# A change to a kernel

A Trainium2 kernel in raw Bass. Each change is traced through the code before it is run; then its result is given, and at the end why.

## The inputs

From the reference program:

~~~python
kernel_name = 'mk_gnn_preln_d4_gnn_r32_7e534f'
~~~

The reference program's inputs, by name, type and shape:

~~~text
x: float32 [3125, 128]
src: int32 [50000]
dst: int32 [50000]
edge_attr_32: float32 [50000, 32]
edge_attr_64: float32 [50000, 64]
edge_type_5: int32 [50000]
node_type_3: int32 [3125]
L0_gnn_We: float32 [3, 64, 128]
L0_gnn_be: float32 [3, 128]
L0_gnn_W1: float32 [3, 128, 128]
L0_gnn_b1: float32 [3, 128]
L0_gnn_W2: float32 [3, 128, 128]
L0_gnn_b2: float32 [3, 128]
L0_gnn_gamma: float32 [3, 128]
L0_gnn_beta: float32 [3, 128]
L1_gnn_WQ: float32 [5, 128, 128]
L1_gnn_WK: float32 [5, 128, 128]
L1_gnn_WV: float32 [5, 128, 128]
L1_gnn_a_vec: float32 [256]
L2_gnn_W_Q: float32 [3, 8, 16, 16]
L2_gnn_W_K: float32 [3, 8, 16, 16]
L2_gnn_W_V: float32 [3, 8, 16, 16]
L2_gnn_W_edge: float32 [5, 8, 16, 16]
L2_gnn_mu: float32 [8, 5]
L2_gnn_W_out: float32 [128, 128]
L2_gnn_b_out: float32 [128]
L2_gnn_ln1_g: float32 [128]
L2_gnn_ln1_b: float32 [128]
L2_gnn_W1: float32 [128, 512]
L2_gnn_b1: float32 [512]
L2_gnn_W2: float32 [512, 128]
L2_gnn_b2: float32 [128]
L2_gnn_ln2_g: float32 [128]
L2_gnn_ln2_b: float32 [128]
L3_gnn_W1: float32 [128, 288]
L3_gnn_b1: float32 [128]
L3_gnn_W2: float32 [128, 128]
L3_gnn_b2: float32 [128]
L3_gnn_Wu: float32 [128, 128]
L3_gnn_bu: float32 [128]
L3_gnn_gamma: float32 [128]
L3_gnn_beta: float32 [128]
~~~

## The kernel

This version passes the check below. Parts that the changes do not touch are left out, as marked.

~~~python
from contextlib import ExitStack
import numpy as np
import concourse.bass as bass
from concourse import mybir
F32 = mybir.dt.float32
I32 = mybir.dt.int32
BF16 = mybir.dt.bfloat16
U8 = mybir.dt.uint8
ALU = mybir.AluOpType
ACT = mybir.ActivationFunctionType
DVE, PE = mybir.EngineType.DVE, mybir.EngineType.PE
AX = mybir.AxisListType.X
P = 128
N, E, D = 3125, 50000, 128
NBLK = (N + P - 1) // P
NPAD = NBLK * P
LASTROWS = N - (NBLK - 1) * P
EA, EB = 64, 32
NREL, NTYPE, NHEAD = 5, 3, 8
HD = D // NHEAD
# ... lines 21 to 23 left out
NT = -(-((E + NBLK * (P - 1)) // P) // (2 * B)) * 2 * B
# ... lines 25 to 32 left out
G = 400
NG = NPAD // G
# ... lines 35 to 37 left out
T1W = D + 4
EAB = EA + EB
# ... lines 40 to 46 stand in the diff
BIG = 1e30
def build(nc, a, out):
    ctx = ExitStack()
    with ctx:
        def sb(name, shape, dt=F32):
            return ctx.enter_context(nc.sbuf_tensor(name, shape, dt))
        def sem(name):
            return ctx.enter_context(nc.semaphore(name))
# ... lines 55 to 63 left out
        tab2 = dram("table_keys_values", [NPAD * NREL, 2 * D])
        tab3 = dram("table_msg", [NPAD, D])
        ident = sb("ident", [P, P])
# ... lines 67 to 74 left out
        score = sb("score", [P, NT * NHEAD])
        X = sb("X", [P, NBLK, D])
        HA = sb("HA", [P, NBLK * (D + W2N)])
        H, AG = HA[:, 0:NPAD].rearrange("p (b d) -> p b d", b=NBLK), HA[:, NPAD:NBLK * (D + W2N)]
        MX = sb("MX", [P, NBLK, NHEAD])
# ... lines 80 to 83 left out
        TY = sb("TY", [P, NT, NREL], BF16)
# ... lines 85 to 95 left out
        small = sb("small", [P, 4, 64])
        small2 = sb("small2", [P, 4, 64])
        small3 = sb("small3", [P, 4, 64])
        small4 = sb("small4", [P, 4, 64])
        gm = sb("gm", [P, 4, B, 10])
        rz = sb("rz", [B * NHEAD, 4, P])
        sf = sb("sf", [B * NHEAD, 2, P])
        stat = sb("stat", [P, 4, 32])
        lnst = sb("lnst", [P, NBLK, 6])
        pcol = sb("pcol", [P, 2])
        wt = sb("wt", [P, 1300])
        bc = sb("bc", [P, 4, D])
        col = sb("col", [P, 16])
        b2row = sb("b2row", [1, D])
        ps = ctx.enter_context(nc.psum_tensor("ps", [P, 8, 512], F32))
        aren = arena[:, :]
        T = [aren[:, i * NPAD:(i + 1) * NPAD] for i in range(5)]
        slotr = sb("slotr", [P, 2, SC], I32)
        joined = sem("joined")
        dve_ch = sem("dve_chain")
        pn_full, pn_free = sem("node_psum_full"), sem("node_psum_free")
        ln_var, ln_std = sem("variance_ready"), sem("deviation_ready")
# ... lines 118 to 149 stand in the diff
        class Join:
            def __init__(self, eng):
                self.eng, self.n = eng, 0
            def to(self, stage):
                upto = STAGES.index(stage) + 1
                assert upto > self.n, stage
                while self.n < upto:
                    self.n += 1
                    self.eng.drain()
                    self.eng.sem_inc(joined, 1)
                    self.eng.wait_ge(joined, 5 * self.n)
        class Chain:
            def __init__(self, eng, s):
                self.eng, self.s, self.n, self.base = eng, s, 0, 0
            def __call__(self, ins):
                self.n += 1
                ins.then_inc(self.s, 1)
                self.eng.wait_ge(self.s, self.base + self.n)
# ... lines 168 to 204 left out
        def run(eng, stages, of=0, head=0):
# ... lines 206 to 278 left out
        XL = AG[:, 0:NPAD].rearrange("p (b d) -> p b d", b=NBLK)
        Qn = XL
# ... lines 281 to 304 left out
        drow = ear[:, :, :].rearrange("p a c -> p (a c)").bitcast(BF16).rearrange("p (s c) -> p s c", s=4)
        junk = msg[:, 0:2].rearrange("p h j w -> p h j w")[:, :, :, 0:NCODE]
# ... lines 307 to 319 stand in the diff
        oN, nrow = (ohT[:, h].rearrange("p b d -> p (b d)").bitcast(BF16).rearrange("p (u c) -> p u c", u=2) for h in range(2))
        NP = [T[3 + i // 2][:, i % 2 * (NPAD // 2):(i % 2 + 1) * (NPAD // 2)].bitcast(BF16).rearrange("p (b d) -> p b d", b=NBLK) for i in range(3)]
# ... lines 322 to 328 stand in the diff
        densum = psf[:, NPAD:NPAD + NBLK * NHEAD].rearrange("p (b g) -> p b g", b=NBLK)
        in_w = {}
# ... lines 331 to 333 left out
        hid_at, out_at, back_at, xt_at = ([GRP + l * (2 * NG + 2 * GRP) + o for l in range(3)] for o in (0, NG, 2 * NG, 2 * NG + GRP))
        hid_done, scaled_act, xt_done = ([GRP + l * (NG + NA + GRP) + o for l in range(3)] for o in (0, NG, NG + NA))
        FULL0, FREE0 = xt_at[2] + GRP, xt_done[2]
        cent_at = [l * (2 * NBLK - NA) for l in range(3)]
# ... lines 338 to 343 stand in the diff
            return slice(z * 512, min(NPAD, z * 512 + 512)), min(512, NPAD - z * 512)
        HID_BANK, OUT_BANK = (7, 0, 1, 2), (3, 4, 5, 6)
        def blocks_scaled(eng, n, l):
            eng.wait_ge(pn_free, scaled_act[l] + min(n, NA))
            if n > NA:
                eng.wait_ge(cent, scaled_dve[l] + n - NA)
        def per_block(v):
            return v.unsqueeze(2).to_broadcast([P, NBLK, D])
# ... lines 352 to 355 left out
        def _(sp):
            join = Join(sp)
            w = [0]
            def load(dst, src, **how):
                w[0] += 16
                sp.dma_start(dst, src, **how).then_inc(w_in, 16)
            def landed():
                sp.wait_ge(w_in, w[0])
# ... lines 364 to 454 left out
            for b in range(NBLK):
                sp.wait_ge(rows_rdy, b + 1)
# ... lines 457 to 459 left out
            for k in range(NB):
                sp.wait_ge(qa.gath[k % 4], 16 * B * (k // 4 + 1))
                if k >= 4:
                    sp.wait_ge(rel_out[k % 4], 16 * (k // 4))
                sp.dma_start(vals[k], vdeep[:, k % DEEP].rearrange("p j d -> p (j d)")).then_inc(rel_out[k % 4], 16)
            sp.wait_ge(dve_made, gm_set)
            for h in range(NHEAD):
                s = slice(h * HD, (h + 1) * HD)
# ... lines 468 to 492 stand in the diff
            join.to("tr_values")
# ... lines 494 to 621 left out
        def _(dve):
# ... lines 623 to 626 left out
            def tt(o, x, y, op):
                return V.tensor_tensor(o, x, y, op)
            def norm(src, dst, relu=False, gb=False):
                for _ in norm_parts(src, dst, relu, gb):
                    pass
# ... lines 632 to 835 left out
            def feature_sums():
                dve.wait_ge(bn_done, NBLK * (norms[0] + 1))
                m0, v0, m1, v1 = (lnst[:, :, c] for c in (1, 2, 4, 5))
                mean, var, gap = (stat[:, q, 0:NBLK] for q in (0, 1, 2))
                ch(tt(mean, m0, m1, ALU.add))
                ch(tt(gap, m0, m1, ALU.subtract))
                ch(tt(var, v0, v1, ALU.add))
                ch(tt(gap, gap, gap, ALU.mult))
                ch(V.scalar_tensor_tensor(var, gap, D / 4, var, ALU.mult, ALU.add))
                ch(V.tensor_scalar(var, var, 1.0 / D, LN_EPS, ALU.mult, ALU.add))
                norms[0] += 1
                dve.sem_inc(ln_var, 1)
                ch(V.tensor_scalar(mean, mean, 0.5, None, ALU.mult))
            def inverse_deviation():
                dve.wait_ge(ln_std, norms[0])
                ch(V.reciprocal(stat[:, 3, 0:NBLK], stat[:, 2, 0:NBLK]))
                dve.sem_inc(rstd_set, 1)
# ... lines 853 to 889 left out
            def rel_features():
# ... lines 891 to 902 left out
                for z in range(GRP):
                    at, n = turned_group(z)
# ... lines 905 to 919 left out
            def split(parts, src, rest):
                ch(V.tensor_copy(parts[0], src))
                ch(tt(rest, src, parts[0], ALU.subtract))
                ch(V.tensor_copy(parts[1], rest))
                ch(tt(parts[2], rest, parts[1], ALU.subtract))
# ... lines 925 to 956 left out
            dve.sem_inc(dve_made, 1)
            ch(V.memset(FR[:, 0:1], 0.0))
            dve.wait_ge(pe_made, sc_turned)
# ... lines 960 to 965 left out
            dve.sem_inc(dve_made, 1)
            dve.wait_ge(act_made, seg_exp)
# ... lines 968 to 971 left out
            dve.sem_inc(dve_made, 1)
# ... lines 973 to 978 stand in the diff
            dve.wait_ge(pe_made, seg_back)
            split([FDP[:, i] for i in range(3)], ps[:, 1:3, 0:NT], FDR)
            for i in range(3):
                for w in range(2):
                    ch(tt(GM[:, :, i, w * NREL:(w + 1) * NREL], TY[:, :, :], FDP[:, i, w, :].unsqueeze(2).to_broadcast([P, NT, NREL]), ALU.mult))
            dve.sem_inc(dve_made, 1)
            def segment_onehots(t):
                if t.late(4):
                    dve.wait_ge(qs2["sums"], t.n - 3)
                tt(ohb[:, t.s4], iota_b[:, :].unsqueeze(1).to_broadcast([P, B, P]),
                   dlb[:, bass.ds(t.k * B, B)].unsqueeze(2).to_broadcast([P, B, P]), ALU.is_equal).then_inc(qs2["onehot"], 1)
# ... lines 990 to 1011 left out
            for b0 in range(0, NBLK, 5):
                _, at = nc.values_load_multi_w_load_instructions(
# ... lines 1014 to 1033 left out
            def pair_logits(t):
# ... lines 1035 to 1037 left out
                got = ps[:, 7, 0:2 * B * 6 * NREL].rearrange("p (j c r) -> p j c r", j=2 * B, c=6)
# ... lines 1039 to 1043 left out
                dve.sem_inc(qa["picked"], 1)
# ... lines 1045 to 1051 left out
                dve.sem_inc(qa["logits"], 1)
# ... lines 1053 to 1056 left out
            def pair_weights(t):
                dve.wait_ge(qa["exp"], t.i + 1)
                if t.late(4):
                    dve.wait_ge(qa["onehot"], t.n - 3)
# ... lines 1061 to 1076 stand in the diff
                dve.wait_ge(resets_in[t.s4], t.u * 16 + 16)
                if t.late(2):
                    dve.wait_ge(qm["back"], t.n - 1)
                V.tensor_tensor_scan(sf[:, t.h, :], rz[:, t.s4, :], ps[0:B * NHEAD, 4 + t.h, 0:P], 0.0, ALU.add, ALU.max).then_inc(qm["scanned"], 1)
            def end_onehots(t):
                if t.late(4):
                    dve.wait_ge(qm["sums"], t.n - 3)
                tt(oh[:, t.s4], iota_n[:, :].unsqueeze(1).to_broadcast([P, B, P]),
                   dl_end[:, bass.ds(t.k * B, B)].unsqueeze(2).to_broadcast([P, B, P]), ALU.is_equal).then_inc(qm["onehot"], 1)
            def max_dst_onehots(t):
# ... lines 1087 to 1090 left out
                V.tensor_scalar(oT[:, t.h, 0], drow[:, t.s4], iota_p, None, ALU.is_equal).then_inc(qm["onehotT"], 1)
            def acc_max(n):
                def body(t):
# ... lines 1094 to 1096 left out
                    got = ps[:, 6 + t.h, 0:B * w].rearrange("p (j c) -> p j c", j=B)
# ... lines 1098 to 1105 left out
                    yield from accumulate(qm, t, into(MX, n), lambda j: cand[:, j, :], ALU.max)
                return body
            def acc_pair(q, agg, w):
                def body(t):
# ... lines 1110 to 1142 stand in the diff
                ch_tr.start(t.k)
                s = small3[:, t.s4, 0:B * NHEAD]
# ... lines 1145 to 1154 left out
                dve.sem_inc(qm["scores"], 1)
# ... lines 1156 to 1225 left out
            dve.sem_inc(dve_made, 1)
            def mp_dst_onehots(t):
# ... lines 1228 to 1231 left out
                V.tensor_scalar(oN[:, t.h], nrow[:, t.h], iota_p, None, ALU.is_equal).then_inc(qp["onehotT"], 1)
            def mp_add(t):
                dve.wait_ge(qp.gath[t.s4], t.u * (16 * B) + 16 * B)
                dve.wait_ge(qp["node"], t.n + 1)
                if t.late(2):
                    dve.wait_ge(qp["relu"], t.n - 1)
# ... lines 1238 to 1246 left out
        def _(act):
            join = Join(act)
            A = nc.scalar
# ... lines 1250 to 1256 stand in the diff
            def turned(dst):
# ... lines 1258 to 1268 stand in the diff
                A.activation(stat[:, 2, 0:NBLK], stat[:, 1, 0:NBLK], ACT.Sqrt).then_inc(ln_std, 1)
            act.wait_ge(cnt_rdy, NBLK + 2)
            for b in range(NBLK):
                A.activation(cum[:, b, :], cum[:, b, :], ACT.Identity, bias=off[0:EP, b:b + 1]).then_inc(moved_by, 1)
            join.to("slots")
            root()
            def relu(q):
                def body(t):
# ... lines 1277 to 1279 left out
                    A.activation(msg[:, t.s4, :, 0:D], mraw[:, t.h], ACT.Relu).then_inc(q["relu"], 1)
                return body
            def attrs_out(t):
# ... lines 1283 to 1285 left out
                A.activation(eato[:, t.h, :], ps[0:EAB, 4, :], ACT.Copy).then_inc(qs["attr_sb"], 1)
                act.wait_ge(qs["attr_sb"], t.n + 1)
                act.dma_start(eat[bass.ds(t.k, 1), :, :].rearrange("a p c -> p (a c)"), eato[:, t.h, :]).then_inc(rout[t.h], 16)
            def copy_rows():
                act.wait_ge(pe_made, rows_turned)
                for w in range(2):
                    A.activation(row16[:, w].rearrange("p g s -> p (g s)"), ps[0:GT, 4 + w, :], ACT.Copy).then_inc(act_made, 1)
                A.activation(keyR, ps[0:GT, 6, :], ACT.Copy).then_inc(act_made, 1)
                act.wait_ge(pe_made, ends_turned)
                A.activation(ENDE, ps[:, 7, 0:NT], ACT.Copy).then_inc(act_made, 1)
            for l in range(3):
                if l == 1:
                    copy_rows()
                if l == 0:
# ... lines 1300 to 1303 left out
                    for z in range(GRP):
                        at, n = turned_group(z)
# ... lines 1306 to 1320 left out
                for z in range(GRP):
                    at, n = turned_group(z)
# ... lines 1323 to 1351 left out
            A.activation(XR, XR, ACT.Exp).then_inc(act_made, 1)
            act.wait_ge(dve_made, comb_in)
            A.activation(NM[:, 0:NREL, :], NM[:, 0:NREL, :], ACT.Exp)
            A.activation(NM[:, 2 * NREL:3 * NREL, :], NM[:, 2 * NREL:3 * NREL, :], ACT.Exp).then_inc(act_made, 1)
            def att_in(t):
                if t.late(4):
                    act.wait_ge(qa["onehotT"], t.n - 3)
                act.dma_start(drow[:, t.s4], slotrow[1:2, bass.ds(t.k * B, B), :].rearrange("w t s -> w (t s)")
                              .to_broadcast([P, B * P])).then_inc(drin[t.s4], 16)
            def att_exp(t):
# ... lines 1362 to 1364 left out
                A.activation(small4[:, t.s4, 2 * B:4 * B], small4[:, t.s4, 0:2 * B], ACT.Exp).then_inc(qa["exp"], 1)
            def weighted_onehots(t):
# ... lines 1367 to 1369 left out
                for j in range(B):
                    ins = A.activation(oh[:, t.s4, j, :], oh[:, t.s4, j, :], ACT.Copy, scale=w[:, j:j + 1])
                ins.then_inc(qa["onehot"], 1)
            def rel_values_back(t):
                act.wait_ge(rel_out[t.s4], t.u * 16 + 16)
                if t.late(4):
# ... lines 1376 to 1384 stand in the diff
                    act.wait_ge(q["turned"], n + 1)
                    if t.has(2):
# ... lines 1387 to 1408 stand in the diff
                if t.late(4):
                    act.wait_ge(qm["sums"], t.n - 3)
                A.activation(gm[:, t.s4, :, 0:NHEAD], ps[:, t.h, 0:B * NHEAD].rearrange("p (j g) -> p j g", j=B), ACT.Copy).then_inc(qm["picked"], 1)
            def max_rows_in(t):
                if t.late(4):
                    act.wait_ge(qm["onehotT"], t.n - 3)
                act.dma_start(drow[:, t.s4], slotrow[1:2, bass.ds(t.k * B, B), :].rearrange("w t s -> w (t s)")
                              .to_broadcast([P, B * P])).then_inc(drin[t.s4], 16)
            run(act, [(7, picked), (0, max_rows_in)])
            join.to("tr_zero")
            def tr_exp(t):
# ... lines 1420 to 1422 left out
                A.activation(msg[:, t.s4, :, D:W2N], small3[:, t.s4, 0:B * NHEAD].rearrange("p (j g) -> p j g", j=B), ACT.Exp).then_inc(qt["exp"], 1)
            def tr_rows_in(t):
                if t.late(4):
                    act.wait_ge(qt["onehotT"], t.n - 3)
                act.dma_start(drow[:, t.s4], slotrow[1:2, bass.ds(t.k * B, B), :].rearrange("w t s -> w (t s)")
                              .to_broadcast([P, B * P])).then_inc(drin[t.s4], 16)
# ... lines 1429 to 1455 left out
            def mp_rows_in(t):
                if t.late(2):
                    act.wait_ge(qp["onehotT"], t.n - 1)
                act.dma_start(nrow[:, t.h], slotrow[1:2, bass.ds(t.k * B, B), :].rearrange("w t s -> w (t s)")
                              .to_broadcast([P, B * P])).then_inc(drin[t.s4], 16)
            run(act, [(0, mp_rows_in), (4, relu(qp))])
            join.to("mp")
# ... lines 1463 to 1472 stand in the diff
            product(T[1], ACT.Relu, col[:, 0:1])
            join.to("mp_updT")
            turned(T[2])
# ... lines 1476 to 1479 left out
        def _(pe):
            join = Join(pe)
            M = nc.tensor
# ... lines 1483 to 1489 stand in the diff
                for g in range((NBLK + 3) // 4):
                    s = group()
                    for j in range(min(4, NBLK - 4 * g)):
                        o = ps[:, s, j * P:(j + 1) * P] if cols is None else ps[0:1, s, j * P:(j + 1) * P]
                        ins = M.transpose(o, src(4 * g + j), ident[:, :])
                    ins.then_inc(pn_full, 1)
            def turn_all(t):
                turn(lambda b: t[:, b, :])
            def product(*terms):
                for g in range(NG):
                    s = group()
                    for n, (w, x) in enumerate(terms):
                        ins = M.matmul(ps[:, s, 0:G], w, x[:, g * G:(g + 1) * G], start=(n == 0), stop=(n == len(terms) - 1))
                    ins.then_inc(pn_full, 1)
# ... lines 1504 to 1651 left out
            def value_products(t):
# ... lines 1653 to 1657 left out
                if b >= 2:
                    pe.wait_ge(rows_rdy, b - 1)
                M.matmul(ps[:, s, :], hb, wt[:, RELW:RELW + 512], start=True, stop=True)
                M.matmul(ps[:, s + 1, 0:D], hb, wt[:, RELW + 512:RELW + NREL * D], start=True, stop=True).then_inc(vt_ps, 1)
            run(pe, [(2, lookups), (0, value_products)], head=HEADK)
            pe.wait_ge(dve_made, sc_set)
            for g in range(NG4):
                ins = M.transpose(ps[0:GT, 0, g * P:(g + 1) * P], S_[:, g * GT:(g + 1) * GT], ident[:, :])
            ins.then_inc(pe_made, 1)
            pe.wait_ge(dve_made, seg_set)
# ... lines 1668 to 1670 left out
            ins.then_inc(pe_made, 1)
            pe.wait_ge(dve_made, gm_set)
            def segment_sums(t):
# ... lines 1674 to 1678 left out
                    ins = M.matmul(ps[:, 3 + t.h, o:o + 9 * NREL], ohb[:, t.s4, j, :],
                                   GM[:, bass.ds(t.k * B + j, 1), :, :].rearrange("p a i c -> p (a i c)"), start=True, stop=True)
# ... lines 1681 to 1690 stand in the diff
                    M.matmul(ps[:, 6, 512 - w:512], iota_b[:, :], KP[:, :, :].rearrange("p i c -> p (i c)")[:, 0:w], start=False, stop=False)
            def att_lookups(t):
# ... lines 1693 to 1708 left out
                ins.then_inc(qa["sums"], 1)
                keep_busy(6, 368)
# ... lines 1711 to 1720 stand in the diff
                    if t.has(2):
                        pe.wait_ge(q["onehotT"], count(t) - 1)
                    for j in range(B):
                        ins = M.transpose(ps[:, t.h, j * P:(j + 1) * P], buf[:, t.s4 % buf.shape[1], j, :], ident[:, :])
                    ins.then_inc(q["turned"], 1)
                return body
            def turn_scores(t):
# ... lines 1728 to 1730 left out
                M.transpose(ps[0:B * NHEAD, 4 + t.h, 0:P], small3[:, t.s4, 0:B * NHEAD], ident[:, :]).then_inc(qm["rows"], 1)
            def turn_maxima(t):
# ... lines 1733 to 1735 left out
                pe.sem_inc(pe_go, 1)
                M.transpose(ps[:, t.h, 0:B * NHEAD], sf[:, t.h, :], ident[0:B * NHEAD, 0:B * NHEAD]).then_inc(qm["back"], 1)
# ... lines 1738 to 1755 left out
            def node_rows(q, rhs, out_of, count, free):
                def body(t):
                    pe.wait_ge(q["onehotT"], count(t) + 1)
                    if t.has(2):
                        pe.wait_ge(q[free], t.n - 1)
# ... lines 1761 to 1765 left out
            def rows_at(v, w):
                return lambda b: v[:, bass.ds(b, 1), 0:w].rearrange("p a w -> p (a w)")
# ... lines 1768 to 1798 stand in the diff
                    pe.wait_ge(qt["picked"], t.n)
                blocks = blocks_of(pe, PE, t)
                for j in range(B):
                    ins = M.matmul(ps[:, 7, j * 3 * NHEAD:(j + 1) * 3 * NHEAD], oT[:, t.h, 0, j * P:(j + 1) * P],
                                   MXP[:, bass.ds(blocks[j], 1), :, :].rearrange("p a i g -> p (a i g)"), start=True, stop=True)
                ins.then_inc(qt["node"], 1)
            def tr_into(t):
                pe.wait_ge(qt["onehot"], t.n + 1)
                pe.wait_ge(qt["messages"], t.n + 1)
                pe.sem_inc(pe_go, 1)
                blocks = blocks_of(pe, PE, t)
                for j in range(B):
                    M.matmul(psf[:, bass.ds(blocks[j] * D, D)], oh[:, t.s4, j, :], msg[:, t.s4, j, 0:D], start=False, stop=False)
                    ins = M.matmul(psf[:, bass.ds(blocks[j] * NHEAD + NPAD, NHEAD)], oh[:, t.s4, j, :], msg[:, t.s4, j, D:W2N],
                                   start=False, stop=False)
                ins.then_inc(qt["sums"], 1)
                keep_busy(9, 176)
# ... lines 1816 to 1823 stand in the diff
            join.to("tr_meanT")
            product((wt[:, 0:D], T[1]))
            join.to("tr_mixT")
# ... lines 1827 to 1840 left out
            for g in range((NBLK + 3) // 4):
# ... lines 1842 to 1845 left out
                ins.then_inc(pn_full, 1)
# ... lines 1847 to 1900 left out
~~~

## The check

Each version is built for the chip and then run in the instruction-level simulator with its race detector on. The run must end, and the outputs must be finite and agree with the reference within bounds. A version can fail by a data race, a semaphore race, a deadlock, NaN or inf, wrong values, a read of memory that it has not written, or a refusal by the build. The simulator fills memory that was never written with NaN and refuses most reads of bytes that still belong to an earlier tile.

## Change 1, to the kernel above

~~~diff
--- before.py
+++ after.py
@@ -40,7 +40,6 @@
 W2N = D + NHEAD
 LN_EPS = 1e-5
 GRP = (NBLK + 3) // 4
-QV_EVACS = 3 * GRP + NG
 NA = 18
 CHUNKS = ((0, 9), (9, 18), (18, NBLK))
 RELW, RELV = 1300 - NREL * D, 1300 - NREL * D - 2 * NREL
@@ -118,32 +117,30 @@
         w_in = sem("weights_in")
         t_out = sem("table_out")
         pool_go, pe_go = (sem(f"{e}_waits_passed") for e in ("pool", "pe"))
-        rows_rdy, vals_rdy = sem("rel_rows_ready"), sem("key_rows_ready")
+        rows_rdy = sem("rel_rows_ready")
         rows_out = [sem(f"rel_rows_out{h}") for h in range(2)]
         keys_out = [sem(f"key_rows_out{h}") for h in range(2)]
         rows_ch = sem("records_chain")
         rank_sem, trs_sem = sem("places_chain"), sem("tr_score_chain")
         bn_done = sem("feature_statistics")
-        outs_set, cent, rstd_set = sem("layer_out_set"), sem("rows_centred"), sem("inverse_deviation_set")
+        outs_set, cent, rstd_set = sem("layer_out_set"), sem("node_rows_set"), sem("inverse_deviation_set")
         resets_in = [sem(f"reset_rows_in{h}") for h in range(4)]
         dve_made, pe_made, act_made = sem("dve_made"), sem("pe_made"), sem("act_made")
-        (x_padded, h_ready, slot_fields, ends_set, ends_taken, relv_set, kq_set, sc_set, seg_in, seg_set, gm_set, comb_in, mr_set, elu_in, node_parts) = range(1, 16)
+        (x_padded, h_ready, slot_fields, ends_set, ends_taken, relv_set, kq_set, sc_set, seg_in, seg_set, gm_set, comb_in, mr_set, node_parts) = range(1, 15)
         (rows_turned, ends_turned, relv_ps, kq_ps, sc_turned, seg_back, rel_sums, tr_sums) = range(1, 9)
-        (dst_rows, src_rows, key_rows, ends_copied, seg_exp, comb_exp, elu_exp) = range(1, 8)
+        (dst_rows, src_rows, key_rows, ends_copied, seg_exp, comb_exp) = range(1, 7)
         rowsd_out = sem("slot_rows_out")
         rel_in = [sem(f"rel_values_in{h}") for h in range(4)]
         rel_out = [sem(f"rel_values_out{h}") for h in range(4)]
         drin = [sem(f"dst_rows_in{h}") for h in range(4)]
         srin = [sem(f"lookup_rows_in{h}") for h in range(4)]
-        kw_ps = sem("key_rows_in_psum")
         values_in = [sem(f"slot_values_in{h}") for h in range(4)]
         values_out = [sem(f"slot_values_out{h}") for h in range(4)]
         weight_set, vt_ps = sem("att_weight_set"), sem("value_rows_in_psum")
         nt_ps, nt_free = sem("node_terms_in_psum"), sem("node_terms_taken")
         STAGES = (["slots", "records"]
-                  + ["rel_vectors", "rel_out"]
-                  + ["tr_clear", "tr_weights", "tr_masked", "tr_T", "tr_keysT", "tr_qv", "tr_keys", "tr_values",
-                     "trA", "tr_zero", "trB", "tr_mean", "tr_meanT", "tr_mixT", "tr_mix", "tr_norm1", "tr_norm1T",
+                  + ["rel_vectors", "tr_values"]
+                  + ["tr_zero", "trB", "tr_mean", "tr_meanT", "tr_mixT", "tr_mix", "tr_norm1", "tr_norm1T",
                      "tr_hiddenT", "tr_ffT", "tr_ff", "tr_out"]
                   + ["mp_weights", "mp_T", "mp_node", "mp_table", "mp", "mp_sumT", "mp_msgT", "mp_updT", "mp_upd",
                      "mp_out"])
@@ -307,13 +304,16 @@
         psf = ps[:, :, :].rearrange("p b c -> p (b c)")
         relsum = psf[:, 0:NPAD].rearrange("p (b d) -> p b d", b=NBLK)
         T3 = [t.rearrange("p (b d) -> p b d", b=NBLK) for t in T]
-        WK_o, WE = 768, score[:, 0:NREL * D]
+        WK_o, WE = 768, score[:, NT:NT + NREL * D]
         WQV = wt[:, 0:NTYPE * 2 * D].rearrange("p (t c) -> p t c", t=NTYPE)
         WKb = wt[:, WK_o:WK_o + NTYPE * D].rearrange("p (t c) -> p t c", t=NTYPE)
         WEb = WE.rearrange("p (t c) -> p t c", t=NREL)
-        ntype_i = small2[:, 1, 0:NBLK].bitcast(I32)
-        ntype_f = small3[:, 1, 0:NBLK]
-        muv = small[:, 0, 0:NHEAD * NREL]
+        muv = small2[:, 2, 0:NHEAD * NREL]
+        TROW, types = T[3], T[4][:, 0:N].bitcast(I32)
+        MXT = aren[:, 0:2 * NTYPE * 512].rearrange("p (s t c) -> p s t c", s=2, t=NTYPE)
+        kTr = aren[:, NPAD:NPAD + 1024].rearrange("p (s c) -> p s c", s=2)
+        zero_b, any_b = b2row[0:1, :].bitcast(BF16)[0:1, 0:P], TY[0:1, 0:104, :].rearrange("p t r -> p (t r)")[0:1, 0:512]
+        Xf = X[:, :, :].rearrange("p b d -> p (b d)")
         flat_ring, flat_msg = (v[:, :, :, :].rearrange("p a b d -> p (a b d)") for v in (ring, msg))
         QB = [v[:, 0:NPAD // 2].bitcast(BF16).rearrange("p (b d) -> p b d", b=NBLK) for v in (flat_ring, flat_msg, AG)]
         q_rest = mraw[:, :, :, :].rearrange("p a b d -> p (a b d)")[:, 0:5 * D].rearrange("p (b d) -> p b d", b=5)
@@ -322,7 +322,7 @@
         n_rest = T3[4][:, NBLK - 4:NBLK, :]
         NED = T[2][0:GT, 0:NG4 * (P + 1)].rearrange("p (g s) -> p g s", g=NG4)
         RSD = T[2][0:GT, 1024:1024 + NG4 * P].rearrange("p (g s) -> p g s", g=NG4)
-        kwb = T[0][:, 0:2 * NREL * D].rearrange("p (h r d) -> p h r d", h=2, r=NREL)
+        kwb = aren[:, NPAD + 1024:NPAD + 1024 + 8 * NREL * D].rearrange("p (s j c) -> p s j c", s=2, j=4)
         kvring = aren[:, NPAD:NPAD + 4 * B * 2 * D].rearrange("p (s j w) -> p s j w", s=4, j=B)
         MXP = T[3][:, 0:NBLK * 3 * NHEAD // 2].bitcast(BF16).rearrange("p (b i g) -> p b i g", b=NBLK, i=3)
         mx_rest = T[3][:, 2 * NPAD // 4:2 * NPAD // 4 + NBLK * NHEAD].rearrange("p (b g) -> p b g", b=NBLK)
@@ -338,6 +338,41 @@
         added_at = cent_at[2] + NBLK
         h_at = cent_at[2] + 2 * NBLK
         scaled_dve = [cent_at[0] + NBLK, cent_at[1] + NBLK, h_at + NBLK]
+        kept_at = scaled_dve[2] + NBLK - NA
+        elu_at = kept_at + GRP
+        hr_at = elu_at + GRP
+        hs_dve, hs_act = hr_at + NBLK, FREE0 + 2 * GRP
+        def group_blocks(z):
+            return range(4 * z, min(NBLK, 4 * z + 4))
+        def group_units(z):
+            return range(2 * z, min(-(-NBLK // 2), 2 * z + 2))
+        def unit_blocks(u):
+            return range(2 * u, min(NBLK, 2 * u + 2))
+        def table_counts():
+            full, free, made = {}, {}, {}
+            f, a, d = FULL0, hs_act + NA, hs_dve + NBLK - NA
+            for i in range(GRP + 2):
+                if i < GRP:
+                    f, d = f + 1, d + NTYPE
+                    full["x", i], made["x", i] = f, d
+                if 0 <= i - 1 < GRP:
+                    f, a = f + 1, a + 1
+                    full["k", i - 1], free["k", i - 1] = f, a
+                    for u in group_units(i - 1):
+                        f, a = f + 1, a + 1
+                        full["qv", u], free["qv", u] = f, a
+                if i >= 2:
+                    for b in group_blocks(i - 2):
+                        f, a = f + 1, a + 1
+                        full["e", b], free["e", b] = f, a
+                    f, d = f + 1, d + 1
+                    full["e4", i - 2], made["e4", i - 2] = f, d
+            return full, free, made, f, a, d
+        full, free, made, FULL1, FREE1, DVE1 = table_counts()
+        def h_scaled(eng, n):
+            eng.wait_ge(pn_free, hs_act + min(n, NA))
+            if n > NA:
+                eng.wait_ge(cent, hs_dve + n - NA)
         def out_block(b):
             return ps[:, b // 4, b % 4 * D:b % 4 * D + D]
         def turned_group(z):
@@ -468,25 +503,25 @@
                 load(WQV[s, :, h * HD:(h + 1) * HD], a["L2_gnn_W_Q"][:, h].rearrange("t d f -> d t f"))
                 load(WQV[s, :, D + h * HD:D + (h + 1) * HD], a["L2_gnn_W_V"][:, h].rearrange("t d f -> d t f"))
                 load(WKb[s, :, s], a["L2_gnn_W_K"][:, h].rearrange("t d f -> d t f"))
-            join.to("tr_clear")
             for h in range(NHEAD):
                 s = slice(h * HD, (h + 1) * HD)
                 load(WEb[s, :, s], a["L2_gnn_W_edge"][:, h].rearrange("t d f -> d t f"))
             load(muv, a["L2_gnn_mu"].rearrange("h r -> (h r)").rearrange("(a c) -> a c", a=1).to_broadcast([P, NHEAD * NREL]))
-            load(ntype_i[:, 0:NBLK - 1], a["node_type_3"][0:(NBLK - 1) * P].rearrange("(b p) -> p b", p=P),
-                 allow_slow_non_contiguous=True)
-            load(ntype_i[0:LASTROWS, NBLK - 1:NBLK], a["node_type_3"][(NBLK - 1) * P:N].rearrange("(p a) -> p a", a=1))
+            sp.wait_ge(dve_made, mr_set)
+            load(types, a["node_type_3"].rearrange("(a n) -> a n", a=1).to_broadcast([P, N]))
+            in_w["tr"] = w[0]
             landed()
-            join.to("tr_keysT")
             t2b = tab2.rearrange("(b p r) (w d) -> b p r w d", p=P, r=NREL, w=2)
-            for b in range(NBLK):
-                sp.wait_ge(pn_free, FREE0 + QV_EVACS + b + 1)
-                sp.dma_start(t2b[b][:, :, 1, :], T3[4][:, b, :].unsqueeze(1).to_broadcast([P, NREL, D])).then_inc(t_out, 16)
-            join.to("tr_qv")
-            t2v = tab2.rearrange("(b p r) (w d) -> b p r w d", p=P, r=NREL, w=2)
-            for b in range(NBLK):
-                sp.wait_ge(vals_rdy, 2 * (b + 1))
-                sp.dma_start(t2v[b][:, :, 0, :], kwb[:, b % 2]).then_inc(keys_out[b % 2], 16)
+            for z in range(GRP + 1):
+                if z < GRP:
+                    for b in group_blocks(z):
+                        sp.wait_ge(pn_free, free["qv", b // 2])
+                        sp.dma_start(t2b[b][:, :, 1, :], T3[4][:, b, :].unsqueeze(1).to_broadcast([P, NREL, D])).then_inc(t_out, 16)
+                if z:
+                    for b in group_blocks(z - 1):
+                        sp.wait_ge(pn_free, free["e", b])
+                        sp.wait_ge(cent, made["e4", z - 1])
+                        sp.dma_start(t2b[b][:, :, 0, :], kwb[:, (z - 1) % 2, b % 4, :].rearrange("p (r d) -> p r d", r=NREL)).then_inc(keys_out[(z - 1) % 2], 16)
             sp.wait_ge(keys_out[0], 16 * 13)
             sp.wait_ge(keys_out[1], 16 * 12)
             sp.wait_ge(t_out, 16 * (7 + NBLK))
@@ -973,6 +1008,7 @@
             for h in range(2):
                 dve.wait_ge(rows_out[h], 16 * (13 - h))
             ch(V.memset(wt[:, 0:WK_o + NTYPE * D], 0.0))
+            ch(V.memset(WE, 0.0))
             dve.wait_ge(act_made, ends_copied)
             ch(V.memset(GM[:, :, 1:3, 2 * NREL:3 * NREL], 0.0))
             ch(tt(GM[:, :, 0, 2 * NREL:3 * NREL], TY[:, :, :], ENDE.unsqueeze(2).to_broadcast([P, NT, NREL]), ALU.mult))
@@ -1061,16 +1097,56 @@
                 tt(small[:, t.s4, 0:2 * B], small4[:, t.s4, 2 * B:4 * B], small3[:, t.s4, 1:4 * B:2], ALU.mult).then_inc(weight_set, 1)
                 yield
             run(dve, [(6, weights), (5, onehots(qa["plain"], qa["sums"], oh)), (4, logits), (2, dst_onehots)])
+            ch(V.memset(gm[:, :, :, NHEAD:NHEAD + 1], 1.0))
+            ch(V.memset(MX[:, :, :], -BIG))
+            ch(V.memset(TROW[:, N:NPAD], -1.0))
+            dve.wait_ge(w_in, in_w["tr"])
+            ch(V.tensor_copy(TROW[:, 0:N], types))
+            for r in range(NREL):
+                own_r = WEb[:, r, :].rearrange("p (h d) -> p h d", h=NHEAD)
+                ch(V.scalar_tensor_tensor(own_r, own_r, float(HD) ** -0.5,
+                                          muv.rearrange("p (h r) -> p h r", h=NHEAD)[:, :, r:r + 1].to_broadcast([P, NHEAD, HD]), ALU.mult, ALU.mult))
             dve.wait_ge(pe_made, rel_sums)
-            neg = T3[0]
-            ch(V.tensor_scalar(neg, relsum, 0.0, None, ALU.min))
-            dve.sem_inc(dve_made, 1)
-            ch(V.tensor_scalar(T3[1], relsum, 0.0, -1.0, ALU.max, ALU.add))
-            ch(tt(X[:, :, :], X[:, :, :], T3[1], ALU.add))
-            dve.wait_ge(act_made, elu_exp)
-            ch(tt(X[:, :, :], X[:, :, :], neg, ALU.add))
-            norm(X[:, :, :], H[:, :, :], relu=True)
-            join.to("rel_out")
+            for z in range(GRP):
+                at, n = turned_group(z)
+                dve.wait_ge(pn_free, FREE0 + z + 1)
+                V.scalar_tensor_tensor(Xf[:, at], ps[:, z, 0:n], 0.0, Xf[:, at], ALU.max, ALU.add).then_inc(cent, 1)
+            for z in range(GRP + 1):
+                if z < GRP:
+                    at, n = turned_group(z)
+                    dve.wait_ge(pn_free, FREE0 + GRP + z + 1)
+                    dve.wait_ge(cent, kept_at + z + 1)
+                    V.scalar_tensor_tensor(Xf[:, at], T[0][:, at], -1.0, Xf[:, at], ALU.add, ALU.add).then_inc(cent, 1)
+                if z:
+                    dve.wait_ge(cent, elu_at + z)
+                    for b in group_blocks(z - 1):
+                        V.bn_stats(lnst[:, b, :], X[:, b, :]).then_inc(bn_done, 1)
+            feature_sums()
+            for b in range(NBLK):
+                V.tensor_scalar(H[:, b, :], X[:, b, :], stat[:, 0, b:b + 1], 0.0, ALU.subtract, ALU.max).then_inc(cent, 1)
+                if b == 5:
+                    inverse_deviation()
+            for b in range(NA, NBLK):
+                dve.wait_ge(cent, hr_at + b + 1)
+                V.tensor_scalar(H[:, b, :], H[:, b, :], stat[:, 3, b:b + 1], None, ALU.mult).then_inc(cent, 1)
+            for i in range(GRP + 2):
+                if i < GRP:
+                    at, n = turned_group(i)
+                    dve.wait_ge(pn_full, full["x", i])
+                    if i >= 2:
+                        dve.wait_ge(pn_full, full["qv", group_units(i - 2)[-1]])
+                    for t in range(NTYPE):
+                        V.scalar_tensor_tensor(MXT[:, i % 2, t, 0:n], TROW[:, at], float(t), ps[:, i % 2, 0:n], ALU.is_equal, ALU.mult).then_inc(cent, 1)
+                z = i - 2
+                if z >= 0:
+                    b0, nz = 4 * z, len(group_blocks(z))
+                    dve.wait_ge(pn_free, free["qv", group_units(z)[-1]])
+                    split([v[:, b0:b0 + nz, :] for v in QB], Qn[:, b0:b0 + nz, :], q_rest[:, 0:nz, :])
+                    dve.wait_ge(pn_full, full["e4", z])
+                    if z >= 2:
+                        dve.wait_ge(keys_out[z % 2], 16 * 4 * (z // 2))
+                    V.tensor_copy(kwb[:, z % 2, 0:nz, 4 * D:], ps[:, 7, 0:nz * D].rearrange("p (j d) -> p j d", j=nz)).then_inc(cent, 1)
+            dve.wait_ge(cent, DVE1)
             ch_acc = Steps(dve, qm["ch_acc"], 2)
             def scan_max(t):
                 dve.wait_ge(qm["rows"], t.n + 1)
@@ -1110,33 +1186,6 @@
                     dve.wait_ge(q["sums"], t.n + 1)
                     yield from accumulate(q, t, into(agg, w), lambda j: ps[:, 4 + 2 * t.h + j // 2, (j % 2) * 256:(j % 2) * 256 + w])
                 return body
-            ch(V.memset(WE, 0.0))
-            ch(V.memset(gm[:, :, :, NHEAD:NHEAD + 1], 1.0))
-            ch(V.memset(ntype_i, 0))
-            ch(V.memset(MX[:, :, :], -BIG))
-            join.to("tr_weights")
-            ch(V.tensor_scalar(muv, muv, float(HD) ** -0.5, None, ALU.mult))
-            ch(V.tensor_copy(ntype_f, ntype_i))
-            for t, o in ((0, T3[3]), (1, T3[4]), (2, XL)):
-                ch(V.tensor_scalar(stat[:, t, 0:NBLK], ntype_f, float(t), None, ALU.is_equal))
-                ch(tt(o, H[:, :, :], per_block(stat[:, t, 0:NBLK]), ALU.mult))
-            join.to("tr_masked")
-            join.to("tr_keysT")
-            for b0 in range(0, NBLK, 5):
-                dve.wait_ge(pn_free, FREE0 + QV_EVACS + b0 + 5)
-                split([v[:, b0:b0 + 5, :] for v in QB], Qn[:, b0:b0 + 5, :], q_rest)
-            join.to("tr_qv")
-            for b in range(NBLK):
-                for part, r0, nr in ((0, 0, 4), (1, 4, 1)):
-                    dve.wait_ge(kw_ps, 2 * b + part + 1)
-                    if b >= 2:
-                        dve.wait_ge(keys_out[b % 2], 16 * (b // 2))
-                    for r in range(r0, r0 + nr):
-                        ins = tt(kwb[:, b % 2, r, :].rearrange("p (h d) -> p h d", h=NHEAD),
-                                 ps[:, 4 + 2 * (b % 2) + part, (r - r0) * D:(r - r0 + 1) * D].rearrange("p (h d) -> p h d", h=NHEAD),
-                                 muv.rearrange("p (h r) -> p h r", h=NHEAD)[:, :, r:r + 1].to_broadcast([P, NHEAD, HD]), ALU.mult)
-                    ins.then_inc(vals_rdy, 1)
-            dve.wait_ge(vals_rdy, 2 * NBLK)
             join.to("tr_values")
             ch_tr = Steps(dve, trs_sem, 3)
             def tr_score(t):
@@ -1250,7 +1299,7 @@
             pn = [0]
             norms = [0]
             def evac(dst, func, bias=0.0, n=1, width=None):
-                act.wait_ge(pn_full, FULL0 + pn[0] + 1)
+                act.wait_ge(pn_full, FULL1 + pn[0] + 1)
                 src = ps[:, 2 * (pn[0] % 2), 0:width]
                 A.activation(dst, src, func, bias=bias).then_inc(pn_free, 1)
                 pn[0] += 1
@@ -1258,11 +1307,11 @@
                 for g in range((NBLK + 3) // 4):
                     n = min(4, NBLK - 4 * g) * P
                     evac(dst[:, g * 512:g * 512 + n], ACT.Copy, width=n)
-                act.wait_ge(pn_free, FREE0 + pn[0])
+                act.wait_ge(pn_free, FREE1 + pn[0])
             def product(dst, func, bias):
                 for g in range(NG):
                     evac(dst[:, g * G:(g + 1) * G], func, bias, width=G)
-                act.wait_ge(pn_free, FREE0 + pn[0])
+                act.wait_ge(pn_free, FREE1 + pn[0])
             def root():
                 norms[0] += 1
                 act.wait_ge(ln_var, norms[0])
@@ -1376,9 +1425,39 @@
                     act.wait_ge(qa["sums"], t.n - 3)
                 act.dma_start(ring[:, t.s4, :, 0:D], vals[bass.ds(t.k, 1)].rearrange("a p (j d) -> p (a j) d", j=B)).then_inc(rel_in[t.s4], 16)
             run(act, [(0, att_in), (7, weighted_onehots), (5, att_exp), (5, rel_values_back)])
-            act.wait_ge(dve_made, elu_in)
-            A.activation(T3[0], T3[0], ACT.Exp).then_inc(act_made, 1)
+            act.wait_ge(pe_made, rel_sums)
+            for z in range(GRP):
+                at, n = turned_group(z)
+                A.activation(T[0][:, at], ps[:, z, 0:n], ACT.Relu, scale=-1.0).then_inc(pn_free, 1)
+            for z in range(GRP):
+                at, n = turned_group(z)
+                act.wait_ge(pn_free, FREE0 + z + 1)
+                A.activation(T[0][:, at], T[0][:, at], ACT.Exp, scale=-1.0).then_inc(pn_free, 1)
             root()
+            act.wait_ge(rstd_set, 5)
+            for b in range(NA):
+                act.wait_ge(cent, hr_at + b + 1)
+                A.activation(H[:, b, :], H[:, b, :], ACT.Copy, scale=stat[:, 3, b:b + 1]).then_inc(pn_free, 1)
+            for i in range(1, GRP + 2):
+                z = i - 1
+                if z < GRP:
+                    at, n = turned_group(z)
+                    act.wait_ge(pn_full, full["k", z])
+                    A.activation(kTr[:, z % 2, 0:n], ps[:, 2, 0:n], ACT.Copy).then_inc(pn_free, 1)
+                    for u in group_units(z):
+                        nu = len(unit_blocks(u))
+                        act.wait_ge(pn_full, full["qv", u])
+                        got = ps[:, 3 + u % 2, 0:nu * 2 * D].rearrange("p (b w d) -> p b w d", b=nu, w=2)
+                        A.activation(Qn[:, 2 * u:2 * u + nu, :], got[:, :, 0, :], ACT.Copy)
+                        A.activation(T3[4][:, 2 * u:2 * u + nu, :], got[:, :, 1, :], ACT.Copy).then_inc(pn_free, 1)
+                z = i - 2
+                if z >= 0:
+                    if z >= 2:
+                        act.wait_ge(keys_out[z % 2], 16 * 4 * (z // 2))
+                    for b in group_blocks(z):
+                        act.wait_ge(pn_full, full["e", b])
+                        A.activation(kwb[:, z % 2, b % 4, 0:4 * D], ps[:, 5 + b % 2, :], ACT.Copy).then_inc(pn_free, 1)
+            act.wait_ge(pn_free, FREE1)
             def onehotT(q, count):
                 def body(t):
                     n = count(t)
@@ -1387,22 +1466,6 @@
                         act.wait_ge(q["node"], n - 1)
                     A.activation(ohT[:, t.h], ps[:, t.h, :].rearrange("p (j d) -> p j d", j=B), ACT.Copy).then_inc(q["onehotT"], 1)
                 return body
-            join.to("rel_out")
-            join.to("tr_masked")
-            turned(T[0])
-            turned(T[1])
-            turned(T[2])
-            join.to("tr_T")
-            product(T[3], ACT.Copy, 0.0)
-            join.to("tr_keysT")
-            assert pn[0] == QV_EVACS
-            for b in range(NBLK):
-                act.wait_ge(pn_full, FULL0 + pn[0] + 1)
-                s = 2 * (pn[0] % 2)
-                A.activation(Qn[:, b, :], ps[:, s, 0:D], ACT.Copy)
-                A.activation(T3[4][:, b, :], ps[:, s, D:2 * D], ACT.Copy).then_inc(pn_free, 1)
-                pn[0] += 1
-            act.wait_ge(pn_free, FREE0 + pn[0])
             join.to("tr_values")
             def picked(t):
                 act.wait_ge(qm["back"], t.n + 1)
@@ -1463,10 +1526,10 @@
             turned(T[3])
             for g in range((NBLK + 3) // 4):
                 n = min(4, NBLK - 4 * g) * P
-                act.wait_ge(pn_full, FULL0 + pn[0] + 1)
+                act.wait_ge(pn_full, FULL1 + pn[0] + 1)
                 A.activation(T[4][0:1, g * 512:g * 512 + n], ps[0:1, 2 * (pn[0] % 2), 0:n], ACT.Copy).then_inc(pn_free, 1)
                 pn[0] += 1
-            act.wait_ge(pn_free, FREE0 + pn[0])
+            act.wait_ge(pn_free, FREE1 + pn[0])
             join.to("mp_sumT")
             product(T[0], ACT.Copy, 0.0)
             join.to("mp_msgT")
@@ -1483,7 +1546,7 @@
             pn = [0]
             def group():
                 if pn[0] >= 2:
-                    pe.wait_ge(pn_free, FREE0 + pn[0] - 1)
+                    pe.wait_ge(pn_free, FREE1 + pn[0] - 1)
                 pn[0] += 1
                 return 2 * ((pn[0] - 1) % 2)
             def turn(src, cols=None):
@@ -1681,10 +1744,8 @@
                 ins.then_inc(qs2["sums"], 1)
             run(pe, [(1, segment_sums)])
             pe.wait_ge(qs2["copied"], NB)
-            any_row = X[0:1, 0:4, :].rearrange("p b d -> p (b d)")
             for z in range(7):
-                n = 512
-                M.matmul(ps[:, z, 0:n], b2row[0:1, :], any_row[:, 0:n], start=True, stop=False)
+                M.matmul(ps[:, z, :], zero_b, any_b, start=True, stop=False)
             pe.wait_ge(dve_made, mr_set)
             def keep_busy(n, w):
                 for _ in range(n):
@@ -1711,10 +1772,9 @@
             keep_busy(14, 368)
             run(pe, [(8, att_sums), (3, att_lookups)])
             for z in range(7):
-                n = 512
-                ins = M.matmul(ps[:, z, 0:n], b2row[0:1, :], any_row[:, 0:n], start=False, stop=True)
+                ins = M.matmul(ps[:, z, :], zero_b, any_b, start=False, stop=True)
             ins.then_inc(pe_made, 1)
-            join.to("rel_out")
+            pe.wait_ge(w_in, in_w["tr"])
             def turn_onehot(q, count, made="onehot", buf=oh):
                 def body(t):
                     pe.wait_ge(q[made] if made else onehot_tr, count(t) + 1)
@@ -1768,31 +1828,48 @@
             own = lambda t: t.n
             def pair(w):
                 return lambda t, j: ps[:, 4 + 2 * t.h + j // 2, (j % 2) * 256:(j % 2) * 256 + w]
-            join.to("tr_masked")
-            turn_all(T3[3])
-            turn_all(T3[4])
-            turn_all(XL)
-            join.to("tr_T")
-            product(*[(WKb[:, t, :], T[t]) for t in range(NTYPE)])
-            join.to("tr_keysT")
-            for b in range(NBLK):
-                s = group()
-                for t in range(NTYPE):
-                    ins = M.matmul(ps[:, s, 0:2 * D], T[t][:, b * P:(b + 1) * P], WQV[:, t, :], start=(t == 0), stop=(t == NTYPE - 1))
-                ins.then_inc(pn_full, 1)
-            join.to("tr_qv")
-            for b in range(NBLK):
-                kb, s = T[3][:, b * P:(b + 1) * P], 4 + 2 * (b % 2)
-                if b >= 2:
-                    pe.wait_ge(vals_rdy, 2 * (b - 1))
-                M.matmul(ps[:, s, :], kb, WE[:, 0:512], start=True, stop=True).then_inc(kw_ps, 1)
-                M.matmul(ps[:, s + 1, 0:D], kb, WE[:, 512:NREL * D], start=True, stop=True).then_inc(kw_ps, 1)
+            for i in range(GRP + 2):
+                if i < GRP:
+                    h_scaled(pe, min(NBLK, 4 * i + 4))
+                    if i >= 2:
+                        pe.wait_ge(cent, made["x", i - 2])
+                    for b in group_blocks(i):
+                        ins = M.transpose(ps[:, i % 2, (b % 4) * P:(b % 4) * P + P], H[:, b, :], ident[:, :])
+                    ins.then_inc(pn_full, 1)
+                z = i - 1
+                if 0 <= z < GRP:
+                    at, n = turned_group(z)
+                    pe.wait_ge(cent, made["x", z])
+                    if z:
+                        pe.wait_ge(pn_free, free["k", z - 1])
+                    for t in range(NTYPE):
+                        ins = M.matmul(ps[:, 2, 0:n], WKb[:, t, :], MXT[:, z % 2, t, 0:n], start=(t == 0), stop=(t == NTYPE - 1))
+                    ins.then_inc(pn_full, 1)
+                    for u in group_units(z):
+                        if u >= 2:
+                            pe.wait_ge(pn_free, free["qv", u - 2])
+                        for b in unit_blocks(u):
+                            for t in range(NTYPE):
+                                ins = M.matmul(ps[:, 3 + u % 2, (b % 2) * 2 * D:(b % 2) * 2 * D + 2 * D], MXT[:, z % 2, t, (b % 4) * P:(b % 4) * P + P],
+                                               WQV[:, t, :], start=(t == 0), stop=(t == NTYPE - 1))
+                        ins.then_inc(pn_full, 1)
+                z = i - 2
+                if z >= 0:
+                    pe.wait_ge(pn_free, free["k", z])
+                    for b in group_blocks(z):
+                        if b >= 2:
+                            pe.wait_ge(pn_free, free["e", b - 2])
+                        M.matmul(ps[:, 5 + b % 2, :], kTr[:, z % 2, (b % 4) * P:(b % 4) * P + P], WE[:, 0:512], start=True, stop=True).then_inc(pn_full, 1)
+                    if z:
+                        pe.wait_ge(cent, made["e4", z - 1])
+                    for b in group_blocks(z):
+                        ins = M.matmul(ps[:, 7, (b % 4) * D:(b % 4) * D + D], kTr[:, z % 2, (b % 4) * P:(b % 4) * P + P], WE[:, 512:NREL * D], start=True, stop=True)
+                    ins.then_inc(pn_full, 1)
             join.to("tr_values")
             run(pe, [(8, max_sums), (2, max_lookups), (4, turn_scores), (6, turn_maxima)])
             join.to("tr_zero")
             for z in range(7):
-                n = 512
-                M.matmul(ps[:, z, 0:n], b2row[0:1, :], wt[0:1, 0:n], start=True, stop=False)
+                M.matmul(ps[:, z, :], zero_b, any_b, start=True, stop=False)
             def tr_lookups(t):
                 pe.wait_ge(qt["onehotT"], t.n + 1)
                 if t.late(1):
@@ -1816,8 +1893,7 @@
             keep_busy(28, 176)
             run(pe, [(6, tr_into), (3, tr_lookups)])
             for z in range(7):
-                n = 512
-                ins = M.matmul(ps[:, z, 0:n], b2row[0:1, :], wt[0:1, 0:n], start=False, stop=True)
+                ins = M.matmul(ps[:, z, :], zero_b, any_b, start=False, stop=True)
             ins.then_inc(pe_made, 1)
             join.to("tr_mean")
             turn_all(T3[0])
~~~

### Trace

1. Hunks in order.
   - `QV_EVACS` is dropped, `vals_rdy`/`kw_ps` go, and `elu_in`/`elu_exp` leave the milestones. `STAGES` shrinks.
   - `WE` moves to `score[:, NT:NT+640]` and `muv` to `small2[:, 2]`. `TROW` is T[3], `types` T[4], and `MXT`, `kTr`, `kwb` are arena views. `zero_b`/`any_b` are bf16 views of `b2row` and `TY`.
   - New counts are added for `cent`, `pn_free` and `pn_full`.
   - SP loads earlier and stores tables per group. DVE gets the `WE` memset, a split ELU, norm, masked transposes and `QB` splits.
   - ACT gets ELU, scaling and evacuations. PE gets a pipeline over banks 0-7, and the zero matmuls change operands.

2. Constants. NBLK=25, GRP=7, NG=8, NA=18. `xt_at[2]`=7+60+23=90, so FULL0=97. `xt_done[2]`=7+66+26=99=FREE0. `h_at`=114, `scaled_dve[2]`=139, `kept_at`=146, `elu_at`=153, `hr_at`=160, `hs_dve`=185, `hs_act`=113.
   DVE increments `cent` 7 (to 153), 7 (160), 25 (185), 7 (192). ACT increments `pn_free` 7+7 (113), then 18 (131). `table_counts` starts from a=131, d=192. These agree.

3. Milestones. Old `elu_in` was 14 and `node_parts` 15. The removed block's `dve.sem_inc(dve_made, 1)` goes with it, so `node_parts`=14. `elu_exp` was the last ACT value and its increment and wait both go. No printed wait on a dropped name remains. Pool's join calls are left out, so its stage names cannot be checked.

4. ELU. ACT writes T[0]=Relu(-x), then Exp(-T[0])=exp(min(x,0)). DVE adds max(x,0), then T[0]-1, which is the right value.
   Could ACT and DVE meet in bank z? DVE waits `FREE0 + z + 1`, which is ACT's relu of that bank; ACT is then in z+1. The Trainium skill's PSUM page makes a same-bank overlap an error, and this wait removes it. The exp has its own wait on the relu. The second add waits 99+7+z+1, ACT's exp z, and `kept_at + z + 1`. `bn_stats` for group z-1 waits `elu_at + z`, which that group's add produces. Group 6 has n=128.

5. Norm. `feature_sums` chains `mean` and `var` before `stat[:, 0]` is used as a scalar. H=max(X-mean,0) is then scaled by a positive reciprocal, which equals relu of the norm.
   Does ACT read `stat[:, 3]` in time? It waits `rstd_set` 5 and `hr_at + b + 1`. Whether this is the fifth norm depends on omitted calls, so the literal 5 cannot be derived from the printed lines. DVE's own scaling of blocks 18..24 follows `ch(V.reciprocal...)` and waits for each block.

6. Count order in the pipeline. PE issues x_i, k_(i-1), qv units, e blocks, e4, the same order as `full`. ACT from i=1 issues k, qv, e, as in `free`. DVE issues three per x, then one per e4, as in `made`. DVE1=192+21+7=220. `group_units(6)` is [12] with block 24 only, so nu=1 and nz=1.

7. First trips.
   - PE i=0: `h_scaled` with n=4 needs `pn_free` 117; x0 goes to bank 0, full 98. DVE writes MXT slot 0, `cent` 195.
   - PE i=1: x1 goes to bank 1, then k0 to bank 2 after 195, and qv0, qv1 to banks 3 and 4. ACT frees k0 and both units.
   - PE i=2: x2 waits `made["x", 0]`. Then k1 waits free k0, and qv2/qv3 wait free qv0/qv1. e0..e3 go to banks 5/6, e2 waiting free e0. ACT reaches e0 after k1, qv2 and qv3, all already issued ahead of e0. Then e4 goes to bank 7.
   - DVE i=2: x2 waits full qv1, so MXT slot 0 is finished being read, by k0 as well.
   No cycle forms.

8. Middle and last trips. i=4: `h_scaled` n=20 needs `pn_free` 131 and `cent` 187, produced by block 19. kTr slot z%2 is rewritten after full k_z, which follows e4_(z-2) on PE; the Trainium skill's TensorE page says matmuls complete in program order. Bank 7 is refilled after `made["e4", z - 1]`. At i=8 only e24 and e4_6 remain.

9. Keys output. SP sends values of group z, then keys of group z-1. ACT and DVE rewrite a `kwb` slot at z=2 after `keys_out[0]` 64, the four stores of group 0. Could group 2's stores fill that count? SP issues them only after `made["e4", 2]` and free e, both after those waits. Totals are 4+4+4+1=13 and 12, matching SP's final waits. `t_out` still receives 25 value stores.
   SP's group 1 values need only ACT i=2, so ACT at i=4 waiting for group 0 keys is not blocked.

10. Arena. MXT is 0:3072 inside T[0]; its old contents were read by the completed ELU. kTr is 3200:4224 and `kwb` is 4224:9344, short of T[3] at 9600. ACT's writes to `T3[4]` come after the `types` copy: `full["qv"]` follows PE's wait on `made["x"]`, which follows DVE's chained copy.

11. Does `QB[2]` overwrite live `Qn`? Both start at AG. Group z writes floats 256z..256z+255, meaning Qn blocks 2z and 2z+1. For z=0 these are its own blocks, but `parts[2]` is written from `rest` after the last source read, each step chained. Later groups overwrite consumed blocks; ACT's newer blocks lie above.

12. Weights. The `WE` memset precedes `gm_set`, and SP's loads follow `sp.wait_ge(dve_made, gm_set)`. DVE scales after `w_in` reaches `in_w["tr"]`, which counts every load issued so far; SP then waits `landed()`. Scaling columns by mu[h, r]/sqrt(16) before the product equals the old scaling after it. PE sees scaled `WE` through `made["x"]` and the DMA weights through its own `w_in` wait. Pads get type -1, hence zero rows that are written and finite.

13. Zero matmuls. `any_b` needs 512 of 520 bf16 values of TY, one partition; `zero_b` is 128 bf16 zeros if `b2row` is zero, as the old matmuls also required. Both operands are bf16 in SBUF. TY is read after `gm_set` work, so it has been written. PSUM gets +0 from finite operands.

14. Early writes. `types` goes to T[4] after `mr_set`, TROW to T[3] before `rel_sums`, `muv` to `small2[:, 2]` and `WE` to score columns 416..1055 while attention runs. Are `KP`, which `keep_busy` reads, or other attention buffers there? Their definitions and the uses of small2 are left out. No printed attention line after `mr_set` touches these bytes. This stays the open risk, with `rstd_set` 5.

15. Later users. `evac`, `turned`, `product` and `group` move to FULL1/FREE1 with `pn` starting at 0 on both sides. The first two groups are unguarded but come after joins that drain every engine.

16. Weighing. All printed counts, slots and banks close. The riskiest printed access is DVE rewriting MXT slots while PE reads them, closed by `dve.wait_ge(pn_full, full["qv", group_units(i - 2)[-1]])`. What remains rests on unseen aliases, with a race as the likeliest miss. The forecast is a pass.

Verdict before the run: it passes the check (chance of passing: 79 in 100).

### Result

The version passed the check. It also gave the right result on a Trainium2 chip.

## Why change 1 passed

A near version failed with a semaphore race:

~~~text
SemaphoreRace: Activation (I-20805) waits for semaphore $113 key_rows_out0 >= 32, which can be met by SP (I-958) (incremented it to 16), SP (I-964) (incremented it to 32) and also by SP (I-978) (incremented it to 48), SP (I-984) (incremented it to 64): on hardware the wait may pass after either.
~~~

From that version to this one:

~~~diff
--- before.py
+++ after.py
@@ -522,5 +522,5 @@
                         sp.wait_ge(pn_free, free["e", b])
                         sp.wait_ge(cent, made["e4", z - 1])
-                        sp.dma_start(t2b[b][:, :, 0, :], kwb[:, (z - 1) % 2, b % 4, :].rearrange("p (r d) -> p r d", r=NREL)).then_inc(keys_out[b % 2], 16)
+                        sp.dma_start(t2b[b][:, :, 0, :], kwb[:, (z - 1) % 2, b % 4, :].rearrange("p (r d) -> p r d", r=NREL)).then_inc(keys_out[(z - 1) % 2], 16)
             sp.wait_ge(keys_out[0], 16 * 13)
             sp.wait_ge(keys_out[1], 16 * 12)
@@ -1145,6 +1145,5 @@
                     dve.wait_ge(pn_full, full["e4", z])
                     if z >= 2:
-                        for h in range(2):
-                            dve.wait_ge(keys_out[h], 16 * 2 * (z - 1))
+                        dve.wait_ge(keys_out[z % 2], 16 * 4 * (z // 2))
                     V.tensor_copy(kwb[:, z % 2, 0:nz, 4 * D:], ps[:, 7, 0:nz * D].rearrange("p (j d) -> p j d", j=nz)).then_inc(cent, 1)
             dve.wait_ge(cent, DVE1)
@@ -1455,6 +1454,5 @@
                 if z >= 0:
                     if z >= 2:
-                        for h in range(2):
-                            act.wait_ge(keys_out[h], 16 * 2 * (z - 1))
+                        act.wait_ge(keys_out[z % 2], 16 * 4 * (z // 2))
                     for b in group_blocks(z):
                         act.wait_ge(pn_full, full["e", b])
~~~

The easiest place to break is the reuse of the two `kwb` slots: ACT and DVE refill slot `z % 2` while SP's stores of group z-2 may still be reading it.

The near version incremented `keys_out[b % 2]` and waited `16 * 2 * (z - 1)` on both semaphores, so 32 at z=2. `keys_out[0]` gets 16 and 32 from blocks 0 and 2 of group 0, then 48 and 64 from blocks 4 and 6 of group 1. These are the four SP stores in the message. Group 1's stores wait for `free["e", b]` and `made["e4", 1]`, and the group 2 value stores ahead of them on SP wait for `free["qv", b // 2]`; all of these are reached before the z=2 waits. Both groups can therefore be in flight, and either can supply the 32.

The passing version increments `keys_out[(z - 1) % 2]` and waits `16 * 4 * (z // 2)`. Slot 0's semaphore then counts groups 0, 2, 4 and 6 only. Group 2's stores need ACT's and DVE's group 2 writes, which stand after the wait for 64. The 64 can thus come only from group 0's four complete stores.

The rule is the message's: a wait must not be reachable by an increment that it does not count and that is ordered neither after the wait nor after the increments it counts. The Trainium skill's DMA page agrees, since DMAs in flight that share a semaphore can fill a count early. The chip run was correct; the near version on a chip is not run.

The trace in hindsight. Step 9 decided it: it asked whether group 2's stores could fill the count of 64 and closed that with `made["e4", 2]` and the free e counts. Its totals recount as 4+4+4+1=13 and 4+4+4=12. Step 16 ranked the `MXT` slots as the riskiest access, while the near version broke at `keys_out`.

Step 3 (Pool's joins), step 5 (`rstd_set` 5) and step 14 (aliases of `small2`, `score` and the attention buffers) rested on left-out lines, and step 13 assumed that `b2row` is zero. The pass shows that none of these failed the check; it does not print the missing lines.

To carry over. When stores out of a reused ring are regrouped, for instance give each slot its own semaphore as here, and check that each later store counted on it is ordered after the wait for the earlier ones or after their increments.
